# A change to a kernel

A Trainium2 kernel in raw Bass. Each change is traced through the code before it is run; then its result is given, and at the end why.

## The inputs

From the reference program:

~~~python
kernel_name = 'mk_xattn_ffn_d1_seqx_r4_57d4df'
~~~

The reference program's inputs, by name, type and shape:

~~~text
x: float32 [16, 112, 256]
ctx_1024: float32 [16, 375, 256]
mask_BxS2_ik0: int32 [16, 375]
L0_xattn_Wq: float32 [256, 256]
L0_xattn_bq: float32 [256]
L0_xattn_Wk: float32 [256, 256]
L0_xattn_bk: float32 [256]
L0_xattn_Wv: float32 [256, 256]
L0_xattn_bv: float32 [256]
L0_xattn_Wo: float32 [256, 256]
L0_xattn_bo: float32 [256]
L0_ffn_router_w: float32 [256, 8]
L0_ffn_w1: float32 [8, 256, 512]
L0_ffn_w2: float32 [8, 512, 256]
~~~

## The kernel

This version passes the check below. Parts that the changes do not touch are left out, as marked.

~~~python
from contextlib import ExitStack
import concourse.bass as bass
from concourse import mybir
F32 = mybir.dt.float32
F32R = mybir.dt.float32r
I32 = mybir.dt.int32
ALU = mybir.AluOpType
ACT = mybir.ActivationFunctionType
AX = mybir.AxisListType
P = 128
B, S, D = 16, 112, 256
C = 375
CP = C + 1
H, DK = 16, 16
E, F = 8, 512
KD = D // P
KF = F // P
KT = 3
CT = C // KT
PAIRS = H // 2
# ... lines 21 to 23 left out
GB = 4
NG = B // GB
SG = GB * S
# ... lines 27 to 36 left out
R_MASK, R_MAX, ROWS = 96, 98, 100
A1 = 64
VM = A1 + 2 * DK + 1
VW = VM + 1
OW = 2 * DK + 1
# ... lines 42 to 45 left out
N_FILLS = 10
LOOPS = (B - 6) // 2
class Batch:
    def __init__(self, i, off):
        self.i, self.off = i, off
        self.par, self.turn, self.n = off % 2, i + off // 2, 2 * i + off
    def after(self, k):
        return Batch(self.i, self.off + k)
def xattn_moe_kernel(nc, x_rows, x_tiles, ctx_t, mask, wq_t, wk_t, wv_t, wo_t, bq, bk, bv, bo,
                     router_w, w1, w2, out):
    ctx = ExitStack()
    with ctx:
        def sem(name):
            return ctx.enter_context(nc.semaphore(name))
# ... lines 60 to 74 left out
        rw_raw = sb("router_raw", [P, KD, E])
        rwh = sb("router_hi", [P, KD, E], F32R)
        rwl = sb("router_lo", [P, KD, E], F32R)
        bv_b = sb("bv_b", [P, D])
        bo_b = sb("bo_b", [P, D])
        bq_c = sb("bq_c", [P, KD])
        bk_c = sb("bk_c", [P, KD])
        mask_c = sb("mask_c", [2, 2])
        stats = sb("stats", [P, B, 6])
        moments = sb("moments", [P, B, 2])
        std = sb("std", [P, B])
        rstd = sb("rstd", [P, B])
        pos = sb("gate_pos", [P, NT, E])
        eps_c = sb("eps_c", [P, 1])
        w1_raw = sb("w1_raw", [P, KD, F])
        w2_raw = sb("w2_raw", [P, KF, D])
        wraw = [w1_raw[:, 0:2, 0:256], w1_raw[:, 0:2, 256:512], w2_raw[:, 0:2, :], w2_raw[:, 2:4, :]]
# ... lines 92 to 111 left out
        ks = [sb(f"k_stack{p}", [P, PAIRS, CP], F32R) for p in range(2)]
        qs = [sb(f"q_stack{p}", [P, PAIRS, 2 * S], F32R) for p in range(2)]
        vf = sb("v_f32", [CT, KT, D])
        vs = [sb(f"v_stack{p}", [CT, KT, PAIRS, VW], F32R) for p in range(2)]
        q_hl_at = cursor["at"]
        pf = [sb(f"probs_f32{p}", [CT, KT, 4 * S]) for p in range(2)]
        ph = [sb(f"probs_hi{p}", [CT, KT, 4 * S], F32R) for p in range(2)]
        pl = [sb(f"probs_lo{p}", [CT, KT, 4 * S], F32R) for p in range(2)]
        ot_at = cursor["at"]
        ot = [sb(f"out_t{n}", [VM, 4 * S]) for n in range(QUADS)]
        neg_max = sb("neg_max", [S, H])
        mx_h = sb("max_hi", [H, S], F32R)
        mx_l = sb("max_lo", [H, S], F32R)
        rsum = sb("rsum", [S, H])
        ah = sb("attn_rows", [S, D])
        al = sb("attn_rows_by_lo", [S, D])
        attn_end = cursor["at"]
        cursor["at"] = q_hl_at
        qh = [sb(f"q_hi{p}", [P, KD, SG], F32R) for p in range(2)]
        ql = [sb(f"q_lo{p}", [P, KD, SG], F32R) for p in range(2)]
        xr = sb("x_rows_sb", [S, B, D])
        assert cursor["at"] <= ot_at
        cursor["at"] = ot_at
        qf = sb("q_f32", [P, KD, SG])
        assert cursor["at"] <= ot_at + 2 * 4 * S * 4
        cursor["at"] = attn_start
        x2 = sb("x2", [P, NT, D])
        assert cursor["at"] <= attn_start + 6 * KD * CP * 4, "x2 lies where the context's parts were"
# ... lines 140 to 144 left out
        xn2 = sb("xn2", [P, NT, D])
# ... lines 146 to 152 left out
        assert cursor["top"] <= nc.sbuf_usable_end, (cursor, nc.sbuf_usable_end)
        ps = ctx.enter_context(nc.psum_tensor("ps", [P, 8, 512], F32))
        k_scratch = [nc.dram_tensor(f"k_scratch{p}", [KD, H // KD, PARTS, DK, CP], F32).ap() for p in range(2)]
        q_scratch = nc.dram_tensor("q_scratch", [KD, H // KD, PARTS, DK, T], F32).ap()
        aw_in = [sem(f"aw_in{n}") for n in range(4)]
        ctx_in = [sem(f"ctx_in{p}") for p in range(2)]
        k_written = [sem(f"k_written{p}") for p in range(2)]
# ... lines 160 to 167 stand in the diff
            "wh_ready", "wl_ready", "rw_ready"))
        ch_ready, cl_ready, keep_ready, mrow_ready = (sem(n) for n in (
            "ch_ready", "cl_ready", "keep_ready", "mrow_ready"))
        kproj_done, kf_ready, kh_ready, kl_ready = (sem(n) for n in (
            "kproj_done", "kf_ready", "kh_ready", "kl_ready"))
        vproj_done, vf_ready, vh_ready, vl_ready = (sem(n) for n in (
            "vproj_done", "vf_ready", "vh_ready", "vl_ready"))
        smax_done, max_read, maxt_done, mx_ready = (sem(n) for n in (
            "smax_done", "max_read", "maxt_done", "mx_ready"))
        st_done, pf_ready, ph_ready, pl_even, pl_odd, pv_done = (sem(n) for n in (
            "st_done", "pf_ready", "ph_ready", "pl_even", "pl_odd", "pv_done"))
        ot_ready, ott_done, rsum_ready, o_read, an_ready, at_done = (sem(n) for n in (
            "ot_ready", "ott_done", "rsum_ready", "o_read", "an_ready", "at_done"))
        th_ready, tl_ready = (sem(n) for n in (
            "th_ready", "tl_ready"))
        stats_ready, mom_ready, std_ready, rstd_ready, xn_ready = (sem(n) for n in (
            "stats_ready", "mom_ready", "std_ready", "rstd_ready", "xn_ready"))
        xt_done, xh_ready, xl_ready = (sem(n) for n in (
            "xt_done", "xh_ready", "xl_ready"))
        qproj_done, qf_ready, qh_ready, ql_ready = (sem(n) for n in (
            "qproj_done", "qf_ready", "qh_ready", "ql_ready"))
        xb_ready, oproj_done, resid_added, chain_step, xn2_ready = (sem(n) for n in (
            "xb_ready", "oproj_done", "resid_added", "chain_step", "xn2_ready"))
        ft_done, fh_ready, fl_ready, route_done = (sem(n) for n in (
            "ft_done", "fh_ready", "fl_ready", "route_done"))
        logits_read, shifted_ready, gate_exp = (sem(n) for n in (
            "logits_read", "shifted_ready", "gate_exp"))
        ew_ready, h_done, hf_ready, hh_ready, hl_ready = (sem(n) for n in (
            "ew_ready", "h_done", "hf_ready", "hh_ready", "hl_ready"))
        y_done, y_added, out_written = (sem(n) for n in (
            "y_done", "y_added", "out_written"))
        v_rows = vf[:, :, :].rearrange("p k (h a d) -> p (k h) a d", a=2, d=DK)
        def v_part(b, part):
            cols = vs[b.par][:, :, :, :].rearrange("p k h n -> p (k h) n")
            return cols[:, :, DK * part:DK * part + A1 + DK].rearrange(
                "p h (a d) -> p h a d", d=DK)[:, :, 0::A1 // DK, :]
        def group(t, g):
# ... lines 205 to 208 left out
        def has(b):
            return not isinstance(b.n, int) or 0 <= b.n < B
        @block.sync
        def _(sp):
            def load_ctx(b):
                if not early(b, 2):
                    sp.wait_ge(ch_ready, b.n - 1)
                    sp.wait_ge(cl_ready, b.n - 1)
                    sp.wait_ge(keep_ready, b.n - 1)
                for k in range(KD):
                    sp.dma_start(c_raw[b.par][:, k, 0:C], ctx_t[k, :, bass.ds(b.n, 1), :]
                                 .rearrange("p a n -> p (a n)")).then_inc(ctx_in[b.par], 16)
                sp.dma_start(m_raw[b.par][:, 0:C], mask[bass.ds(b.n, 1), :].to_broadcast([P, C]))\
                    .then_inc(ctx_in[b.par], 16)
            def write_keys(b):
                sp.wait_ge(kh_ready, b.n + 1)
                sp.wait_ge(kl_ready, b.n + 1)
                for c, src in enumerate((kh, kh, kl)):
                    for t in range(KD):
                        sp.dma_start(k_scratch[b.par][t, :, c, :, :], src[:, t, :].bitcast(F32))\
                            .then_inc(k_written[b.par], 16)
            def stack_half(b, f):
# ... lines 231 to 234 left out
                pairs = slice(f * PAIRS // 2, (f + 1) * PAIRS // 2)
                sp.dma_start(ks[b.par][0:R_MASK, pairs, :].bitcast(F32),
                             k_scratch[b.par][f].rearrange("(q a) c d n -> (a c d) q n", a=2))\
                    .then_inc(stacked[b.par][f], 16)
                for a in range(2):
                    sp.dma_start(qs[b.par][48 * a:48 * a + 48, pairs, S * a:S * a + S].bitcast(F32),
# ... lines 241 to 243 left out
                sp.dma_start(ks[b.par][R_MASK:R_MASK + 2, pairs, :].bitcast(F32),
                             m_row[b.par][:, :].bitcast(F32).rearrange("p (a n) -> p a n", a=1)
                             .to_broadcast([2, PAIRS // 2, CP])).then_inc(stacked[b.par][f], 16)
            def stack_max(b):
                sp.wait_ge(mx_ready, 2 * (b.n + 1))
                for r, src in ((0, mx_h), (1, mx_l)):
                    sp.dma_start(qs[b.par][R_MAX + r:R_MAX + r + 1, :, :].bitcast(F32)
                                 .rearrange("p q (a n) -> p (q a) n", a=2),
                                 src[:, :].bitcast(F32)).then_inc(mx_stacked[b.par], 16)
            def turn(b):
                if has(b.after(4)):
                    load_ctx(b.after(4))
                if has(b.after(2)):
                    write_keys(b.after(2))
                    stack_half(b.after(2), 0)
                if has(b.after(1)):
                    stack_max(b.after(1))
# ... lines 261 to 297 stand in the diff
                for off in (2, 3):
                    turn(Batch(i, off))
            sp.wait_ge(wh_ready, 4)
            sp.wait_ge(wl_ready, 4)
            sp.dma_start(w1_raw[:, :, :], w1[0].rearrange("k p n -> p k n")).then_inc(ew_in, 16)
            sp.dma_start(w2_raw[:, :, :], w2[0].rearrange("k p n -> p k n")).then_inc(ew_in, 16)
            for b in range(2 + 2 * LOOPS, B):
                turn(Batch(0, b))
            def load_expert(e):
                sp.wait_ge(ew_ready, 4 * e)
                sp.dma_start(w1_raw[:, :, :], w1[bass.ds(e, 1), :, :, :].rearrange("a k p n -> p (a k) n"))\
                    .then_inc(ew_in, 16)
                sp.dma_start(w2_raw[:, :, :], w2[bass.ds(e, 1), :, :, :].rearrange("a k p n -> p (a k) n"))\
                    .then_inc(ew_in, 16)
            sp.wait_ge(vproj_done, 2 * B)
            sp.dma_start(x2[:, :, :], x_tiles.rearrange("n p d -> p n d")).then_inc(x2_in, 16)
# ... lines 314 to 321 left out
        def _(pool):
# ... lines 323 to 325 left out
            last.then_inc(zeros_set, 1)
            pool.memset(eps_c[:, :], LN_EPS)
            pool.memset(ident[:, :], 0.0).then_inc(ident_set, 1)
            pool.wait_ge(ident_set, 1)
            pool.affine_select(out=ident[:, :], in_=ident[:, :], compare_op=ALU.not_equal, fill=1.0, base=0,
                               pattern=[[-1, P]], channel_multiplier=1).then_inc(ident_set, 1)
            pool.wait_ge(ident_set, 2)
            def ctx_low(b):
                pool.wait_ge(ch_ready, b.n + 1)
                pool.tensor_tensor(cl[b.par][:, :, :], c_raw[b.par][:, :, :], ch[b.par][:, :, :].bitcast(F32),
                                   ALU.subtract).then_inc(cl_ready, 1)
            def key_low(b):
                pool.wait_ge(kh_ready, b.n + 1)
                if not early(b, 1):
                    before = b.after(-1)
                    pool.wait_ge(k_written[before.par], 96 * (before.turn + 1))
                pool.tensor_tensor(kl[:, :, :], kf[:, :, :], kh[:, :, :].bitcast(F32), ALU.subtract)\
                    .then_inc(kl_ready, 1)
            def value_low(b):
                pool.wait_ge(vh_ready, b.n + 1)
                heads = [v_part(b, part) for part in range(2)]
                pool.tensor_tensor(heads[1], v_rows, heads[0].bitcast(F32), ALU.subtract).then_inc(vl_ready, 1)
            def probs_low(b, j):
                pool.wait_ge(ph_ready, QUADS * b.n + j + 1)
                pool.tensor_tensor(pl[j % 2][:, :, :], pf[j % 2][:, :, :], ph[j % 2][:, :, :].bitcast(F32),
                                   ALU.subtract).then_inc(pl_odd, 1)
# ... lines 352 to 379 stand in the diff
                if has(b.after(2)):
                    key_low(b.after(2))
                if has(b.after(3)):
                    ctx_low(b.after(3))
                if has(b):
                    probs_low(b, 1)
                if has(b.after(-1)):
                    add_parts(b.after(-1))
                if has(b.after(1)):
                    value_low(b.after(1))
            def split_high(e, par):
                pool.wait_ge(ew_in, 32 * (e + 1))
# ... lines 392 to 395 left out
            def split_low(e, par):
                pool.wait_ge(ew_ready, 4 * e + 2)
                pool.tensor_tensor(w1l[par][:, :, :], w1_raw[:, :, :], w1h[par][:, :, :].bitcast(F32),
                                   ALU.subtract).then_inc(ew_ready, 1)
                pool.tensor_tensor(w2l[par][:, :, :], w2_raw[:, :, :], w2h[par][:, :, :].bitcast(F32),
                                   ALU.subtract).then_inc(ew_ready, 1)
            turn(first)
            turn(first.after(1))
            with pool.Fori(0, LOOPS) as i:
                for off in (2, 3):
                    turn(Batch(i, off))
            turn(Batch(0, B - 4))
            turn(Batch(0, B - 3))
            pool.wait_ge(ql_ready, NG)
            pool.wait_ge(qproj_done, 2 * NG)
            split_high(0, 0)
            turn(Batch(0, B - 2))
            split_low(0, 0)
# ... lines 414 to 420 stand in the diff
                                   bo_b[:, :].rearrange("p (a n) -> p a n", a=1).to_broadcast([P, 2, D]),
                                   ALU.add).then_inc(xb_ready, 1)
            pool.wait_ge(tl_ready, B)
            for e in range(1, E):
                split_high(e, e % 2)
                split_low(e, e % 2)
        @block.scalar
        def _(act):
            def attn_weight(n):
                act.wait_ge(aw_in[n], 16)
                act.copy(wh[:, n, :, :], wraw[n]).then_inc(wh_ready, 1)
            def ctx_high(b):
                act.wait_ge(ctx_in[b.par], 48 * (b.turn + 1))
                if early(b, 2):
                    act.wait_ge(zeros_set, 1)
                else:
                    act.wait_ge(vproj_done, 2 * (b.n - 1))
                act.copy(ch[b.par][:, :, :], c_raw[b.par][:, :, :]).then_inc(ch_ready, 1)
            def key_high(b):
                act.wait_ge(kf_ready, 2 * (b.n + 1))
                if not early(b, 1):
                    before = b.after(-1)
                    act.wait_ge(k_written[before.par], 96 * (before.turn + 1))
                act.copy(kh[:, :, :], kf[:, :, :]).then_inc(kh_ready, 1)
            def value_high(b):
                act.wait_ge(vf_ready, 2 * (b.n + 1))
                if not early(b, 2):
                    act.wait_ge(pv_done, QUADS * (b.n - 1))
                act.copy(v_part(b, 0), v_rows).then_inc(vh_ready, 1)
# ... lines 450 to 453 left out
            def exps(b, j):
# ... lines 455 to 458 left out
                src = ps[0:CT, BK_ST:BK_ST + KT, 0:4 * S]
                act.activation(pf[j % 2][:, :, :], src, ACT.Exp).then_inc(pf_ready, 1)
                if again:
                    act.wait_ge(pv_done, QUADS * b.n + j - 1)
                act.activation(ph[j % 2][:, :, :], src, ACT.Exp).then_inc(ph_ready, 1)
            def out_copy(b, j):
                act.wait_ge(pv_done, QUADS * b.n + j + 1)
# ... lines 466 to 482 stand in the diff
                    act.wait_ge(qproj_done, 2 * (g - 1))
                act.copy(xh[g % 2][:, :, :], ps[:, 0:2, 0:SG]).then_inc(xh_ready, 1)
            def q_high(g):
                act.wait_ge(qf_ready, 2 * (g + 1))
# ... lines 487 to 502 stand in the diff
                if has(b):
                    exps(b, 0)
                if has(b.after(-1)):
                    out_copy(b.after(-1), 2)
                if has(b.after(2)):
                    key_high(b.after(2))
# ... lines 509 to 512 left out
                if has(b.after(3)):
                    ctx_high(b.after(3))
# ... lines 515 to 517 left out
                if has(b.after(1)):
                    value_high(b.after(1))
# ... lines 520 to 526 left out
            with act.Fori(0, LOOPS) as i:
                for off in (2, 3):
                    turn(Batch(i, off))
            for b in range(2 + 2 * LOOPS, B + 1):
                turn(Batch(0, b))
            def flat_high(g):
                act.wait_ge(ft_done, g + 1)
                act.copy(group(fh, g), ps[:, BK_T + g % 2, :].rearrange("p (k n) -> p k n", k=KD))\
# ... lines 535 to 555 left out
        def _(dve):
            def attn_weight_low(n):
                dve.wait_ge(wh_ready, n + 1)
                dve.tensor_tensor(wl[:, n, :, :], wraw[n], wh[:, n, :, :].bitcast(F32), ALU.subtract)\
                    .then_inc(wl_ready, 1)
            def masks(b):
                dve.wait_ge(ctx_in[b.par], 48 * (b.turn + 1))
                if early(b, 2):
                    dve.wait_ge(zeros_set, 1)
                else:
                    dve.wait_ge(stacked[b.par][1], 64 * b.turn)
                dve.tensor_scalar(keep[b.par][:, :], m_raw[b.par][:, :], 0.0, None, ALU.not_equal)\
                    .then_inc(keep_ready, 1)
                dve.wait_ge(keep_ready, b.n + 1)
                dve.tensor_scalar(m_row[b.par][:, :], keep[b.par][0:2, :], mask_c[:, 0:1], mask_c[:, 1:2],
                                  ALU.mult, ALU.add).then_inc(mrow_ready, 1)
            def keys(b):
                for t in range(KD):
                    dve.wait_ge(kproj_done, 2 * b.n + t + 1)
                    if t == 0 and not early(b, 1):
                        dve.wait_ge(kl_ready, b.n)
                    dve.scalar_tensor_tensor(out=kf[:, t, :], in0=ps[:, BK_KV + t, 0:CP], scalar=bk_c[:, t:t + 1],
                                             in1=keep[b.par][:, :], op0=ALU.add, op1=ALU.mult)\
                        .then_inc(kf_ready, 1)
            def values(b):
                if not early(b, 1):
                    dve.wait_ge(vl_ready, b.n)
                dve.wait_ge(vproj_done, 2 * b.n + 1)
                dve.tensor_tensor(vf[:, 0:2, :], ps[0:CT, BK_KV, :].rearrange("p (k n) -> p k n", k=2),
                                  bv_b[0:CT, :].rearrange("p (a n) -> p a n", a=1).to_broadcast([CT, 2, D]),
                                  ALU.add).then_inc(vf_ready, 1)
                dve.wait_ge(vproj_done, 2 * b.n + 2)
                dve.tensor_tensor(vf[:, 2, :], ps[0:CT, BK_KV + 1, 0:D], bv_b[0:CT, :], ALU.add)\
                    .then_inc(vf_ready, 1)
            def attn_low(b):
                dve.wait_ge(th_ready, b.n + 1)
                col = bass.ds(S * b.n, S)
                dve.tensor_tensor(tl[:, :, col], ps[:, BK_AT, 0:KD * S].rearrange("p (k n) -> p k n", k=KD),
                                  th[:, :, col].bitcast(F32), ALU.subtract).then_inc(tl_ready, 1)
            def max_rows(b):
                dve.wait_ge(maxt_done, b.n + 1)
                if not early(b, 1):
                    before = b.after(-1)
                    dve.wait_ge(mx_stacked[before.par], 32 * (before.turn + 1))
                dve.tensor_copy(mx_h[:, :], ps[0:H, BK_MAX, 0:S]).then_inc(mx_ready, 1)
                dve.wait_ge(mx_ready, 2 * b.n + 1)
                dve.tensor_tensor(mx_l[:, :], ps[0:H, BK_MAX, 0:S], mx_h[:, :].bitcast(F32), ALU.subtract)\
                    .then_inc(mx_ready, 1)
            def maxima(b, heads):
                for h in heads:
                    dve.wait_ge(smax_done, H * b.n + h + 1)
                    if h == 0 and not early(b, 1):
                        dve.wait_ge(maxt_done, b.n)
                    dve.tensor_reduce(neg_max[:, h:h + 1], ps[0:S, BK_MAX + h % 2, 0:CP], AX.X, ALU.max,
                                      negate=True).then_inc(max_read, 1)
            def probs_low(b, j):
                dve.wait_ge(ph_ready, QUADS * b.n + j + 1)
                dve.tensor_tensor(pl[j % 2][:, :, :], pf[j % 2][:, :, :], ph[j % 2][:, :, :].bitcast(F32),
                                  ALU.subtract).then_inc(pl_even, 1)
            def normalise(b):
                dve.wait_ge(ott_done, b.n + 1)
                o = ps[0:S, BK_KV:BK_KV + 2, 0:8 * OW].rearrange("p k (h d) -> p k h d", h=8)
                r = rsum[:, :].rearrange("p (k h) -> p k h", k=2)
                dve.reciprocal(r, o[:, :, :, 2 * DK]).then_inc(rsum_ready, 1)
# ... lines 620 to 622 left out
                wide = rsum[:, :].rearrange("p (k h a) -> p k h a", k=2, a=1).to_broadcast([S, 2, 8, DK])
                for part, dst in ((0, ah), (1, al)):
                    dve.tensor_tensor(dst[:, :].rearrange("p (h k d) -> p k h d", k=2, h=8),
                                      o[:, :, :, DK * part:DK * (part + 1)], wide, ALU.mult).then_inc(o_read, 1)
            first = Batch(0, 0)
            dve.memset(mask_c[:, 0:1], -NEG_LO)
            dve.memset(mask_c[:, 1:2], NEG_LO).then_inc(const_set, 1)
            dve.wait_ge(const_set, 1)
            dve.memset(mask_c[0:1, 0:1], -NEG_HI)
            for e in range(E):
# ... lines 633 to 656 stand in the diff
            def x_low(g):
                dve.wait_ge(xh_ready, g + 1)
                dve.tensor_tensor(xl[g % 2][:, :, :], ps[:, 0:2, 0:SG], xh[g % 2][:, :, :].bitcast(F32),
                                  ALU.subtract).then_inc(xl_ready, 1)
            def queries(g):
                for t in range(KD):
                    dve.wait_ge(qproj_done, 2 * g + t + 1)
                    if g and t == 0:
# ... lines 665 to 691 stand in the diff
                    maxima(after, range(0, 4))
                    values(after)
                    maxima(after, range(4, 10))
                if has(b):
                    probs_low(b, 0)
                if has(after):
                    maxima(after, range(10, 12))
                if has(b.after(3)):
                    masks(b.after(3))
                if has(before):
                    normalise(before)
                if has(after):
                    maxima(after, range(12, H))
                    max_rows(after)
                if has(b):
                    probs_low(b, 2)
                if has(b.after(3)):
                    keys(b.after(3))
# ... lines 710 to 713 left out
            with dve.Fori(0, LOOPS) as i:
                for off in (2, 3):
                    turn(Batch(i, off))
            for b in range(2 + 2 * LOOPS, B + 1):
                turn(Batch(0, b))
# ... lines 719 to 730 left out
            def row_stats(g):
                dve.wait_ge(resid_added, g + 1)
                for n in (2 * g, 2 * g + 1):
                    last = dve.bn_stats(st2[:, n, :], x2[:, n, :])
# ... lines 735 to 757 left out
            def flat_low(g):
                dve.wait_ge(fh_ready, g + 1)
                dve.tensor_tensor(group(fl, g), ps[:, BK_T + g % 2, :].rearrange("p (k n) -> p k n", k=KD),
                                  group(fh, g).bitcast(F32), ALU.subtract).then_inc(fl_ready, 1)
# ... lines 762 to 795 left out
            def h_low(s, par):
                dve.wait_ge(hh_ready, s + 1)
                dve.tensor_tensor(hl[par][:, :, :], hf[par][:, :, :], hh[par][:, :, :].bitcast(F32),
                                  ALU.subtract).then_inc(hl_ready, 1)
# ... lines 800 to 835 left out
        def _(pe):
            def product(o, terms):
                for n, (lhs, rhs) in enumerate(terms):
                    last = pe.matmul(o, lhs, rhs, start=n == 0, stop=n == len(terms) - 1)
                return last
            def project_keys(b):
                pe.wait_ge(ch_ready, b.n + 1)
                pe.wait_ge(cl_ready, b.n + 1)
                if early(b, 4):
                    if b.n:
                        pe.wait_ge(*{1: (vf_ready, 2), 2: (kf_ready, 4), 3: (vf_ready, 4)}[b.n])
                else:
                    pe.wait_ge(o_read, 2 * (b.n - 3))
                for t in range(KD):
                    m = slice(t * P, (t + 1) * P)
                    product(ps[:, BK_KV + t, 0:CP],
                            [(w[:, 0, k, m], c[b.par][:, k, :]) for k in range(KD)
                             for w, c in ((wh, ch), (wl, ch), (wh, cl))]).then_inc(kproj_done, 1)
            def project_values(b, k3):
                if k3 == 0:
                    if early(b, 1):
                        pe.wait_ge(kf_ready, 2)
                    elif has(b.after(1)):
                        pe.wait_ge(kf_ready, 2 * (b.n + 2))
                    else:
# ... lines 861 to 867 stand in the diff
            def head_scores(b, heads):
                for h in heads:
                    if h % HALF == 0:
                        pe.wait_ge(stacked[b.par][h // HALF], 64 * (b.turn + 1))
                    if h >= 2:
                        pe.wait_ge(max_read, H * b.n + h - 1)
                    elif h == 0 and not early(b, 1):
                        pe.wait_ge(mx_ready, 2 * b.n)
                    elif h == 1 and not early(b, 3):
                        pe.wait_ge(tl_ready, b.n - 2)
                    pe.matmul(ps[0:S, BK_MAX + h % 2, 0:CP],
                              qs[b.par][0:R_MAX, h // 2, S * (h % 2):S * (h % 2) + S],
                              ks[b.par][0:R_MAX, h // 2, :], start=True, stop=True).then_inc(smax_done, 1)
            def max_transpose(b):
                pe.wait_ge(max_read, H * (b.n + 1))
                pe.transpose(ps[0:H, BK_MAX, 0:S], neg_max[:, :], ident[0:S, 0:S]).then_inc(maxt_done, 1)
            def quad_scores(b, j):
# ... lines 885 to 888 left out
                for k3 in range(KT):
                    for q in range(2):
                        last = pe.matmul(ps[0:CT, BK_ST + k3, 2 * S * q:2 * S * (q + 1)],
                                         ks[b.par][0:ROWS, 2 * j + q, k3 * CT:(k3 + 1) * CT],
                                         qs[b.par][0:ROWS, 2 * j + q, :], start=True, stop=True)
                last.then_inc(st_done, 1)
            def quad_outputs(b, j):
                pe.wait_ge((pl_even, pl_odd)[j % 2], 2 * b.n + j // 2 + 1)
                if j == 0:
                    pe.wait_ge(vl_ready, b.n + 1)
                if not (early(b, 1) and j < 1):
                    pe.wait_ge(ot_ready, QUADS * b.n + j)
                for q in range(2):
                    cols = slice(2 * S * q, 2 * S * (q + 1))
                    last = product(ps[0:VM, BK_OUT, cols],
                                   [(vs[b.par][:, k3, 2 * j + q, 0:VM], part[j % 2][:, k3, cols])
                                    for k3 in range(KT) for part in (ph, pl)])
# ... lines 906 to 925 left out
            def turn(b):
# ... lines 927 to 931 left out
                if has(after):
                    head_scores(after, range(0, 2))
                    project_values(after, 0)
                    head_scores(after, range(2, 3))
                    project_values(after, 1)
                    head_scores(after, range(3, 4))
                    project_values(after, 2)
                    head_scores(after, range(4, 5))
# ... lines 940 to 943 left out
                if has(after):
                    head_scores(after, range(5, 10))
                if has(b):
                    quad_scores(b, 2)
                if has(after):
                    head_scores(after, range(10, 12))
# ... lines 950 to 953 left out
                if has(after):
                    head_scores(after, range(12, H))
                if has(b):
                    quad_scores(b, 3)
                if has(after):
                    max_transpose(after)
                if has(b):
                    quad_outputs(b, 1)
                if has(b.after(3)):
                    project_keys(b.after(3))
# ... lines 964 to 975 stand in the diff
                    pe.wait_ge(ident_set, 2)
                else:
                    pe.wait_ge(xl_ready, g)
                for k in range(KD):
                    for b in range(GB):
                        last = pe.transpose(ps[:, k, S * b:S * (b + 1)], xr[:, GB * g + b, k * P:(k + 1) * P],
# ... lines 982 to 1005 stand in the diff
                for off in (2, 3):
                    turn(Batch(i, off))
            for b in range(2 + 2 * LOOPS, B + 1):
                turn(Batch(0, b))
            def project_output(g):
                for a in range(2):
                    m = slice((2 * g + a) * P, (2 * g + a + 1) * P)
                    last = product(ps[:, g, D * a:D * (a + 1)],
# ... lines 1014 to 1025 left out
            def route(g):
                pe.wait_ge(fl_ready, g + 1)
                for n in (2 * g, 2 * g + 1):
                    m = slice(n * P, (n + 1) * P)
# ... lines 1030 to 1034 left out
            def hidden(s, g, par, wpar, e):
# ... lines 1036 to 1039 left out
                m = slice(g * TG, (g + 1) * TG)
                for f in range(KF):
                    c = slice(f * P, (f + 1) * P)
# ... lines 1043 to 1058 left out
            pe.wait_ge(wl_ready, 4)
            pe.wait_ge(th_ready, B)
            pe.wait_ge(tl_ready, B)
# ... lines 1062 to 1114 left out
~~~

## The check

Each version is built for the chip and then run in the instruction-level simulator with its race detector on. The run must end, and the outputs must be finite and agree with the reference within bounds. A version can fail by a data race, a semaphore race, a deadlock, NaN or inf, wrong values, a read of memory that it has not written, or a refusal by the build. The simulator fills memory that was never written with NaN and refuses most reads of bytes that still belong to an earlier tile.

## Change 1, to the kernel above

~~~diff
--- before.py
+++ after.py
@@ -160,8 +160,8 @@
         stacked = [[sem(f"stacked{p}_{f}") for f in range(2)] for p in range(2)]
         mx_stacked = [sem(f"mx_stacked{p}") for p in range(2)]
         q_written = [sem(f"q_written{p}") for p in range(2)]
-        bias_in, xr_in, x2_in, rw_in, ew_in = (sem(n) for n in (
-            "bias_in", "xr_in", "x2_in", "rw_in", "ew_in"))
+        bias_in, vo_bias_in, xr_in, x2_in, rw_in, ew_in = (sem(n) for n in (
+            "bias_in", "vo_bias_in", "xr_in", "x2_in", "rw_in", "ew_in"))
         zeros_set, const_set, ident_set, filled = (sem(n) for n in (
             "zeros_set", "const_set", "ident_set", "filled"))
         wh_ready, wl_ready, rw_ready = (sem(n) for n in (
@@ -261,37 +261,50 @@
                 if has(b.after(2)):
                     stack_half(b.after(2), 1)
             first = Batch(0, 0)
-            sp.dma_start(wraw[0], wk_t.rearrange("k p n -> p k n")).then_inc(aw_in[0], 16)
-            sp.wait_ge(zeros_set, 1)
-            load_ctx(first)
-            sp.dma_start(xr[:, :, :], x_rows.rearrange("b s d -> s b d")).then_inc(xr_in, 16)
-            sp.dma_start(wraw[1], wv_t.rearrange("k p n -> p k n")).then_inc(aw_in[1], 16)
-            sp.dma_start(bk_c[:, :], bk).then_inc(bias_in, 16)
-            sp.dma_start(bv_b[:, :], bv.to_broadcast([P, D])).then_inc(bias_in, 16)
-            sp.dma_start(bq_c[:, :], bq).then_inc(bias_in, 16)
-            load_ctx(first.after(1))
-            sp.dma_start(wraw[2], wq_t.rearrange("k p n -> p k n")).then_inc(aw_in[2], 16)
-            sp.dma_start(wraw[3], wo_t.rearrange("k p n -> p k n")).then_inc(aw_in[3], 16)
-            sp.dma_start(bo_b[:, :], bo.to_broadcast([P, D])).then_inc(bias_in, 16)
-            sp.dma_start(rw_raw[:, :, :], router_w.rearrange("k p n -> p k n")).then_inc(rw_in, 16)
-            write_keys(first)
-            load_ctx(first.after(2))
-            write_keys(first.after(1))
-            load_ctx(first.after(3))
-            for g in range(NG):
+            def load_rows(group):
+                sp.dma_start(xr[:, group, :], x_rows[group].rearrange("b s d -> s b d")).then_inc(xr_in, 16)
+            def load_weight(n, w):
+                sp.dma_start(wraw[n], w.rearrange("k p n -> p k n")).then_inc(aw_in[n], 16)
+            def write_queries(g):
                 sp.wait_ge(qh_ready, g + 1)
                 sp.wait_ge(ql_ready, g + 1)
                 for c, src in enumerate((qh, ql, qh)):
                     for t in range(KD):
                         sp.dma_start(q_scratch[t, :, c, :, SG * g:SG * g + SG],
                                      src[g % 2][:, t, :].bitcast(F32)).then_inc(q_written[g % 2], 16)
+            second = first.after(1)
+            load_weight(0, wk_t)
+            sp.wait_ge(zeros_set, 1)
+            load_ctx(first)
+            load_rows(slice(0, GB))
+            sp.dma_start(bk_c[:, :], bk).then_inc(bias_in, 16)
+            sp.dma_start(bq_c[:, :], bq).then_inc(bias_in, 16)
+            load_weight(1, wq_t)
+            load_rows(slice(GB, B))
+            load_weight(2, wv_t)
+            sp.dma_start(bv_b[:, :], bv.to_broadcast([P, D])).then_inc(vo_bias_in, 16)
+            load_ctx(second)
+            load_weight(3, wo_t)
+            sp.dma_start(bo_b[:, :], bo.to_broadcast([P, D])).then_inc(vo_bias_in, 16)
+            sp.dma_start(rw_raw[:, :, :], router_w.rearrange("k p n -> p k n")).then_inc(rw_in, 16)
+            write_keys(first)
+            write_queries(0)
+            sp.wait_ge(q_written[0], 96)
+            sp.wait_ge(filled, 3)
+            for f in range(2):
+                stack_half(first, f)
+            load_ctx(first.after(2))
+            write_keys(second)
+            write_queries(1)
+            load_ctx(first.after(3))
             sp.wait_ge(filled, N_FILLS)
+            for f in range(2):
+                stack_half(second, f)
+            write_queries(2)
+            stack_max(first)
+            write_queries(3)
             for p in range(2):
                 sp.wait_ge(q_written[p], 96 * NG // 2)
-            for b in (first, first.after(1)):
-                for f in range(2):
-                    stack_half(b, f)
-            stack_max(first)
             turn(first)
             turn(first.after(1))
             with sp.Fori(0, LOOPS) as i:
@@ -352,28 +365,41 @@
             def add_parts(b):
                 pool.wait_ge(o_read, 2 * (b.n + 1))
                 pool.tensor_tensor(ah[:, :], ah[:, :], al[:, :], ALU.add).then_inc(an_ready, 1)
+            def query_low(g):
+                pool.wait_ge(qh_ready, g + 1)
+                if g >= 2:
+                    pool.wait_ge(q_written[g % 2], 96)
+                pool.tensor_tensor(ql[g % 2][:, :, :], qf[:, :, :], qh[g % 2][:, :, :].bitcast(F32), ALU.subtract)\
+                    .then_inc(ql_ready, 1)
+            fills = [(ks[0][R_MASK:ROWS, :, :], 1.0), (qs[0][0:R_MASK, :, :], 0.0), (qs[0][R_MASK:ROWS, :, :], 1.0),
+                     (vs[0][:, :, :, OW - 1::A1], 1.0), (vs[0][:, :, :, OW:A1], 0.0),
+                     (ks[1][R_MASK:ROWS, :, :], 1.0), (qs[1][0:R_MASK, :, :], 0.0), (qs[1][R_MASK:ROWS, :, :], 1.0),
+                     (vs[1][:, :, :, OW - 1::A1], 1.0), (vs[1][:, :, :, OW:A1], 0.0)]
+            assert len(fills) == N_FILLS
+            def fill(numbers):
+                for n in numbers:
+                    what, value = fills[n]
+                    pool.memset(what.bitcast(F32), value).then_inc(filled, 1)
+                    pool.wait_ge(filled, n + 1)
             first = Batch(0, 0)
+            second = first.after(1)
+            fill(range(0, 2))
             ctx_low(first)
             pool.wait_ge(cl_ready, 1)
-            fills = [(vs[p][:, :, :, OW - 1::A1], 1.0) for p in range(2)]
-            fills += [(vs[p][:, :, :, OW:A1], 0.0) for p in range(2)]
-            fills += [(ks[p][R_MASK:ROWS, :, :], 1.0) for p in range(2)]
-            fills += [(qs[p][0:R_MASK, :, :], 0.0) for p in range(2)]
-            fills += [(qs[p][R_MASK:ROWS, :, :], 1.0) for p in range(2)]
-            assert len(fills) == N_FILLS
-            for n, (what, value) in enumerate(fills):
-                if n == 2:
-                    ctx_low(first.after(1))
-                    pool.wait_ge(cl_ready, 2)
-                if n == 4:
-                    key_low(first)
-                    value_low(first)
-                    pool.wait_ge(kl_ready, 1)
-                    pool.wait_ge(vl_ready, 1)
-                pool.memset(what.bitcast(F32), value).then_inc(filled, 1)
-                pool.wait_ge(filled, n + 1)
-            key_low(first.after(1))
+            fill(range(2, 5))
+            key_low(first)
+            ctx_low(second)
+            query_low(0)
+            pool.wait_ge(ql_ready, 1)
+            fill(range(5, 8))
+            value_low(first)
+            pool.wait_ge(vl_ready, 1)
+            fill(range(8, N_FILLS))
+            key_low(second)
+            query_low(1)
+            query_low(2)
             ctx_low(first.after(2))
+            query_low(3)
             def turn(b):
                 if has(b.after(-1)):
                     probs_low(b.after(-1), 3)
@@ -414,7 +440,7 @@
             turn(Batch(0, B - 1))
             turn(Batch(0, B))
             pool.wait_ge(x2_in, 16)
-            pool.wait_ge(bias_in, 64)
+            pool.wait_ge(vo_bias_in, 32)
             for g in range(NTG):
                 pair = slice(2 * g, 2 * g + 2)
                 pool.tensor_tensor(x2[:, pair, :], x2[:, pair, :],
@@ -466,17 +492,13 @@
                 if j == 0 and not early(b, 1):
                     act.wait_ge(ott_done, b.n)
                 act.copy(ot[j][:, :], ps[0:VM, BK_OUT, 0:4 * S]).then_inc(ot_ready, 1)
-            attn_weight(0)
-            first = Batch(0, 0)
-            ctx_high(first)
-            attn_weight(1)
-            ctx_high(first.after(1))
-            attn_weight(2)
-            act.wait_ge(mom_ready, B)
-            act.wait_ge(ident_set, 1)
-            act.activation(std[0:S, :], moments[0:S, :, 1], ACT.Sqrt, bias=eps_c[0:S, :]).then_inc(std_ready, 1)
-            key_high(first)
-            value_high(first)
+            def x_std(g):
+                act.wait_ge(mom_ready, GB * (g + 1))
+                if g == 0:
+                    act.wait_ge(ident_set, 1)
+                cols = slice(GB * g, GB * (g + 1))
+                act.activation(std[0:S, cols], moments[0:S, cols, 1], ACT.Sqrt, bias=eps_c[0:S, :])\
+                    .then_inc(std_ready, 1)
             def x_high(g):
                 act.wait_ge(xt_done, g + 1)
                 if g >= 2:
@@ -487,16 +509,32 @@
                 if g >= 2:
                     act.wait_ge(q_written[g % 2], 96)
                 act.copy(qh[g % 2][:, :, :], qf[:, :, :]).then_inc(qh_ready, 1)
+            first = Batch(0, 0)
+            second = first.after(1)
+            attn_weight(0)
+            ctx_high(first)
+            x_std(0)
+            attn_weight(1)
             x_high(0)
-            key_high(first.after(1))
-            for g in range(NG):
-                if g + 1 < NG:
-                    x_high(g + 1)
-                q_high(g)
+            key_high(first)
+            x_std(1)
+            ctx_high(second)
+            attn_weight(2)
+            q_high(0)
+            x_high(1)
+            x_std(2)
+            value_high(first)
+            key_high(second)
+            q_high(1)
+            x_high(2)
+            x_std(3)
+            q_high(2)
+            x_high(3)
+            ctx_high(first.after(2))
+            q_high(3)
             attn_weight(3)
             act.wait_ge(rw_in, 16)
             act.copy(rwh[:, :, :], rw_raw[:, :, :]).then_inc(rw_ready, 1)
-            ctx_high(first.after(2))
             for p in range(2):
                 act.wait_ge(q_written[p], 96 * NG // 2)
             def turn(b):
@@ -633,24 +671,18 @@
                 dve.memset(pos[:, :, e:e + 1], float(E - e))
             dve.memset(mask_c[0:1, 1:2], NEG_HI).then_inc(const_set, 1)
             dve.wait_ge(const_set, 2)
-            attn_weight_low(0)
-            masks(first)
-            attn_weight_low(1)
-            dve.wait_ge(bias_in, 64)
-            dve.wait_ge(xr_in, 16)
-            for b in range(B):
-                dve.bn_stats(stats[0:S, b, :], xr[:, b, :]).then_inc(stats_ready, 1)
-            for b in range(B):
-                dve.wait_ge(stats_ready, b + 1)
-                dve.bn_aggr(moments[0:S, b, :], stats[0:S, b, :]).then_inc(mom_ready, 1)
-            keys(first)
-            values(first)
-            masks(first.after(1))
-            attn_weight_low(2)
-            dve.wait_ge(std_ready, 1)
-            dve.reciprocal(rstd[0:S, :], std[0:S, :]).then_inc(rstd_ready, 1)
-            dve.wait_ge(rstd_ready, 1)
+            def x_stats(g):
+                dve.wait_ge(xr_in, 16 if g == 0 else 32)
+                for b in range(GB * g, GB * (g + 1)):
+                    dve.bn_stats(stats[0:S, b, :], xr[:, b, :]).then_inc(stats_ready, 1)
+                for b in range(GB * g, GB * (g + 1)):
+                    dve.wait_ge(stats_ready, b + 1)
+                    dve.bn_aggr(moments[0:S, b, :], stats[0:S, b, :]).then_inc(mom_ready, 1)
             def normalise_x(g):
+                dve.wait_ge(std_ready, g + 1)
+                cols = slice(GB * g, GB * (g + 1))
+                dve.reciprocal(rstd[0:S, cols], std[0:S, cols]).then_inc(rstd_ready, 1)
+                dve.wait_ge(rstd_ready, g + 1)
                 for b in range(GB * g, GB * (g + 1)):
                     dve.tensor_scalar(xr[:, b, :], xr[:, b, :], moments[0:S, b, 0:1], rstd[0:S, b:b + 1],
                                       ALU.subtract, ALU.mult).then_inc(xn_ready, 1)
@@ -665,27 +697,42 @@
                         dve.wait_ge(ql_ready, g)
                     dve.tensor_scalar(qf[:, t, :], ps[:, (2, BK_OUT)[t], 0:SG], bq_c[:, t:t + 1], DK ** -0.5,
                                       ALU.add, ALU.mult).then_inc(qf_ready, 1)
-                dve.wait_ge(qh_ready, g + 1)
-                dve.tensor_tensor(ql[g % 2][:, :, :], qf[:, :, :], qh[g % 2][:, :, :].bitcast(F32), ALU.subtract)\
-                    .then_inc(ql_ready, 1)
+            second, third = first.after(1), first.after(2)
+            attn_weight_low(0)
+            x_stats(0)
+            masks(first)
             normalise_x(0)
+            dve.wait_ge(bias_in, 32)
+            keys(first)
+            attn_weight_low(1)
             x_low(0)
-            keys(first.after(1))
+            x_stats(1)
             normalise_x(1)
-            for g in range(NG):
-                if g + 1 < NG:
-                    x_low(g + 1)
-                if g + 2 < NG:
-                    normalise_x(g + 2)
-                queries(g)
+            queries(0)
+            attn_weight_low(2)
+            x_low(1)
+            dve.wait_ge(vo_bias_in, 32)
+            values(first)
+            x_stats(2)
+            normalise_x(2)
+            masks(second)
+            keys(second)
+            queries(1)
+            x_low(2)
+            maxima(first, range(0, 8))
+            x_stats(3)
+            normalise_x(3)
+            queries(2)
+            x_low(3)
+            maxima(first, range(8, H))
+            max_rows(first)
+            queries(3)
+            masks(third)
+            keys(third)
             attn_weight_low(3)
             dve.wait_ge(rw_ready, 1)
             dve.tensor_tensor(rwl[:, :, :], rw_raw[:, :, :], rwh[:, :, :].bitcast(F32), ALU.subtract)\
                 .then_inc(rw_ready, 1)
-            masks(first.after(2))
-            keys(first.after(2))
-            maxima(first, range(H))
-            max_rows(first)
             def turn(b):
                 after, before = b.after(1), b.after(-1)
                 if has(after):
@@ -861,7 +908,7 @@
                         pe.wait_ge(o_read, 2 * (b.n - 2))
                 m = slice(k3 * CT, (k3 + 1) * CT)
                 last = product(ps[0:CT, BK_KV + k3 // 2, D * (k3 % 2):D * (k3 % 2) + D],
-                               [(c[b.par][:, k, m], w[:, 1, k, :]) for k in range(KD)
+                               [(c[b.par][:, k, m], w[:, 2, k, :]) for k in range(KD)
                                 for w, c in ((wh, ch), (wh, cl), (wl, ch))])
                 if k3 != 0:
                     last.then_inc(vproj_done, 1)
@@ -964,12 +1011,6 @@
                 if has(before):
                     attn_transpose(before)
             first = Batch(0, 0)
-            pe.wait_ge(wl_ready, 1)
-            project_keys(first)
-            pe.wait_ge(wl_ready, 2)
-            for k3 in range(KT):
-                project_values(first, k3)
-            project_keys(first.after(1))
             def x_transpose(g):
                 pe.wait_ge(xn_ready, GB * (g + 1))
                 if g == 0:
@@ -982,24 +1023,35 @@
                                             ident[0:S, 0:S])
                 last.then_inc(xt_done, 1)
             def project_queries(g):
-                pe.wait_ge(wl_ready, 3)
+                pe.wait_ge(wl_ready, 2)
                 pe.wait_ge(xl_ready, g + 1)
                 for t in range(KD):
                     if g >= 1:
                         pe.wait_ge(qf_ready, 2 * g - 1 + t)
                     m = slice(t * P, (t + 1) * P)
                     product(ps[:, (2, BK_OUT)[t], 0:SG],
-                            [(w[:, 2, k, m], x[g % 2][:, k, :]) for k in range(KD)
+                            [(w[:, 1, k, m], x[g % 2][:, k, :]) for k in range(KD)
                              for w, x in ((wh, xh), (wl, xh), (wh, xl))]).then_inc(qproj_done, 1)
+            pe.wait_ge(wl_ready, 1)
+            project_keys(first)
             x_transpose(0)
-            for g in range(NG):
-                if g + 1 < NG:
-                    x_transpose(g + 1)
-                project_queries(g)
+            project_queries(0)
+            x_transpose(1)
+            pe.wait_ge(wl_ready, 3)
+            for k3 in range(KT):
+                project_values(first, k3)
+            project_keys(first.after(1))
+            project_queries(1)
+            x_transpose(2)
+            pe.wait_ge(filled, 3)
+            head_scores(first, range(0, 8))
+            project_queries(2)
+            x_transpose(3)
+            head_scores(first, range(8, H))
+            max_transpose(first)
+            project_queries(3)
             project_keys(first.after(2))
             pe.wait_ge(filled, N_FILLS)
-            head_scores(first, range(H))
-            max_transpose(first)
             turn(first)
             turn(first.after(1))
             with pe.Fori(0, LOOPS) as i:
~~~

### Trace

1. Hunks in order.
- Names: `vo_bias_in` is added beside `bias_in`.
- SP: `xr` is loaded in two parts. Weight slots 1 and 2 swap (wq, wv). Query writes and batch 0/1 stacking interleave.
- Pool: `query_low` is new (`ql`, `qf`), and the fills are reordered.
- Pool tail: `bias_in, 64` becomes `vo_bias_in, 32`.
- ACT: `x_std(g)` per group, with a new prologue order.
- DVE: `x_stats(g)`, per-group reciprocal, the subtraction into `ql` removed, new order, maxima of batch 0 in two parts.
- PE: weight index 1 for queries and 2 for values, new order, `head_scores(first)` split 0..7 and 8..15.

2. Biases. `bk` and `bq` raise `bias_in` to 32. `bv` and `bo` raise `vo_bias_in` to 32. DVE waits `bias_in, 32` before `keys(first)` and `vo_bias_in, 32` before `values(first)`. Each wait asks for the full sum of its two DMAs, so no partial mixture can satisfy it. `queries` follows the first wait and reads `bq_c`. The Pool tail reads `bo_b` after 32. Both semaphores are sound.

3. `xr_in`. SP issues `load_rows(slice(0, GB))` with `.then_inc(xr_in, 16)`. It then issues two bias loads, `load_weight(1, wq_t)`, and `load_rows(slice(GB, B))` with the same increment. Does SP wait on anything between them? `load_rows` and `load_weight` hold only a `dma_start`, and the bias lines are bare `dma_start` calls. The last wait before both is `zeros_set`, inside `load_ctx(first)` none for an early batch. Both row loads can therefore be in flight together.

4. The reader is `dve.wait_ge(xr_in, 16 if g == 0 else 32)`. For g=0 the threshold is 16, but the total from both DMAs is 32. The Trainium skill's page "DMA: Bandwidth & Descriptors" says that a DMA's engines post their increments independently, that completion is not FIFO per issuing engine, and that two in-flight DMAs sharing one semaphore let a wait pass before the first has landed. Example: 12 increments from rows 0..3 and 4 from rows 4..15 give 16. DVE then runs `bn_stats` on `xr[:, 0, :]` with part of the group missing. Before the change there was one DMA and one threshold of 16.

5. Could another line hold the second load behind the first's completion? Nothing on SP depends on DVE's `xr` read, and `zeros_set` was passed earlier. No printed line does it. For g=1..3 the wait of 32 is the complete sum. The fault is confined to `x_stats(0)`.

6. Do other shared semaphores have the same shape?
- `ctx_in[0]`: 48 for batch 0. Batch 2's load waits `ch_ready, 1`, and ACT had waited for 48. Ordered.
- `q_written[0]`: group 2's writes wait `qh_ready, 3`, and `q_high(2)` waits `q_written[0], 96`. Ordered. The same chain holds for index 1 with `q_high(3)`.
- `k_written`: each parity receives one batch in the prologue.
- `filled`: Pool waits after every increment.

7. Weight slots. Slot 1 holds wq, and `project_queries` uses `w[:, 1, k, m]` after `wl_ready, 2`. Slot 2 holds wv, and values use `w[:, 2, k, :]` after PE's `wl_ready, 3`. DVE makes the low parts in order 0, 1, 2, each after `wh_ready, n + 1`. The indices agree.

8. Fills. Fills 0..2 are `ks[0]` rows 96..99, `qs[0]` rows 0..95 and `qs[0]` rows 96..99. SP waits `filled, 3` before `stack_half(first, f)`, and PE waits it before head scores. Row writes by stacking thus come after the memsets. Batch 1 stacking waits `N_FILLS`. The `vs` fills cover columns 32, 33..63 and repeats of 32 by 64, while `value_high` writes 0..15 and 64..79 and `value_low` 16..31 and 80..95: disjoint.

9. `ql` on Pool. `query_low(g)` waits `qh_ready, g + 1` and, from g=2, `q_written[g % 2], 96`. `qh` written implies that `qf_ready` was met. DVE `queries(g)` waits `ql_ready, g` before overwriting `qf`, and that also covers ACT's read. All operands are SBUF, legal for Pool.

10. Per-group statistics. `x_std(g)` waits `mom_ready, 4(g+1)`. The reciprocal waits `std_ready, g + 1`, and `normalise_x` waits `rstd_ready, g + 1`. `eps_c` is set before `ident_set` 1 in Pool code, and ACT's wait for it is kept at g=0.

11. Is there a cycle? PE `project_queries(1)` needs `xl_ready` 2, and DVE does `x_low(1)` before `values(first)`. ACT `key_high(second)` needs DVE `keys(second)`, which follows `x_stats(2)` and `normalise_x(2)`, and ACT's `x_std(2)` precedes it. `maxima(first, range(0, 8))` needs SP's first stacking, which needs `ql_ready` 1 and `filled` 3, both early on Pool. `queries(2)` needs `ql_ready` 2, from Pool after `key_low(second)`, which ACT feeds earlier. `query_low(2)` precedes `ctx_low(first.after(2))`; that one needs ACT's third `ctx_high`, placed before `q_high(3)`. `queries(3)` needs `ql_ready` 3, already supplied. SP's `stack_max(first)` needs `max_rows(first)`, which needs nothing from `write_queries(3)`. No cycle appears in the printed lines.

12. PSUM. x transposes use banks 0..1. Group g waits `xl_ready, g`, and each low copy follows the high one. `project_keys(first.after(1))` waits `vf_ready` 2 and the third waits `kf_ready` 4, both kept. The numbers of `BK_MAX`, `BK_ST` and `BK_OUT` are left out, so overlap of early head scores with queries cannot be settled here.

13. Weighing. The order of waits, fills, weights and `ql` holds. The one certain defect is structural: `xr_in, 16` can be met by increments of either row load. It is met at the first `x_stats(0)`, near the start of the run. The stale read is its possible consequence, while the ambiguous wait exists on every schedule. The forecast is a semaphore race on `xr_in`.

Verdict before the run: it fails with a semaphore race (chance of passing: 10 in 100).

### Result

The version failed with a semaphore race.

~~~text
SemaphoreRace: DVE (I-1492) waits for semaphore $118 xr_in >= 16, which can be met by SP (I-162) (incremented it to 16) and also by SP (I-166) (incremented it to 32): on hardware the wait may pass after either.
~~~

## Trying a fix

Step 4 found it: I-162 and I-166 are the two `load_rows` copies, and `xr_in >= 16` on $118 is the group-0 wait of `x_stats`. Counting each copy on its own semaphore repairs it, without making SP wait before the loads queued between them.

~~~diff
--- before.py
+++ after.py
@@ -161,6 +161,6 @@
         mx_stacked = [sem(f"mx_stacked{p}") for p in range(2)]
         q_written = [sem(f"q_written{p}") for p in range(2)]
-        bias_in, vo_bias_in, xr_in, x2_in, rw_in, ew_in = (sem(n) for n in (
-            "bias_in", "vo_bias_in", "xr_in", "x2_in", "rw_in", "ew_in"))
+        bias_in, vo_bias_in, xr_in, xr_rest_in, x2_in, rw_in, ew_in = (sem(n) for n in (
+            "bias_in", "vo_bias_in", "xr_in", "xr_rest_in", "x2_in", "rw_in", "ew_in"))
         zeros_set, const_set, ident_set, filled = (sem(n) for n in (
             "zeros_set", "const_set", "ident_set", "filled"))
@@ -262,6 +262,6 @@
                     stack_half(b.after(2), 1)
             first = Batch(0, 0)
-            def load_rows(group):
-                sp.dma_start(xr[:, group, :], x_rows[group].rearrange("b s d -> s b d")).then_inc(xr_in, 16)
+            def load_rows(group, landed):
+                sp.dma_start(xr[:, group, :], x_rows[group].rearrange("b s d -> s b d")).then_inc(landed, 16)
             def load_weight(n, w):
                 sp.dma_start(wraw[n], w.rearrange("k p n -> p k n")).then_inc(aw_in[n], 16)
@@ -277,9 +277,9 @@
             sp.wait_ge(zeros_set, 1)
             load_ctx(first)
-            load_rows(slice(0, GB))
+            load_rows(slice(0, GB), xr_in)
             sp.dma_start(bk_c[:, :], bk).then_inc(bias_in, 16)
             sp.dma_start(bq_c[:, :], bq).then_inc(bias_in, 16)
             load_weight(1, wq_t)
-            load_rows(slice(GB, B))
+            load_rows(slice(GB, B), xr_rest_in)
             load_weight(2, wv_t)
             sp.dma_start(bv_b[:, :], bv.to_broadcast([P, D])).then_inc(vo_bias_in, 16)
@@ -673,5 +673,5 @@
             dve.wait_ge(const_set, 2)
             def x_stats(g):
-                dve.wait_ge(xr_in, 16 if g == 0 else 32)
+                dve.wait_ge(xr_in if g == 0 else xr_rest_in, 16)
                 for b in range(GB * g, GB * (g + 1)):
                     dve.bn_stats(stats[0:S, b, :], xr[:, b, :]).then_inc(stats_ready, 1)
~~~

Each semaphore now has one DMA and a wait for its full 16, so no other increment can meet either wait. Groups 1 to 3 read only rows of the second copy. One semaphore is added. The larger risk is a fault hidden behind this one in the new order, such as a PSUM bank shared by early scores and queries. A pass is likely. Chance of passing: 80 in 100.

The patched version failed with a data race.

~~~text
PsumBankConflict: PSUM bank conflict (core 0): PE WRITE(ps) and the earlier DVE READ(ps) both use PSUM bank 2, partitions 0-31, and nothing orders them: the earlier instruction is DVE instruction #106 and engine PE is only synchronized with DVE instructions through #105. Two engines may not access one 2048-byte PSUM bank within the same 32-partition quadrant at the same time, reads included and whether or not their bytes overlap (here partitions 0-127 on DVE and 0-124 on PE): the bank is one single-ported RAM per partition and the hardware does not arbitrate. On trn2 the NEFF runs to completion and NRT reports TRAINIUM_NC_ERROR_TYPE_PSUM_COLLISION (NRT_EXEC_COMPLETED_WITH_ERR, code 1004), a colliding read can return corrupted data and a colliding Activation or DVE write is mostly dropped; measured for every pairing of a PE write, an Activation read or write and a DVE read or write in one block, clean across quadrants and across banks. Order the two with a semaphore wait, or put them on different banks. (neuron-cc's scheduler fences such pairs, in a pass concourse does not run; Tile s
~~~

### A second try, on top of the first

The `xr_in` race is gone; the run shows a fault it hid. Counting DVE's data instructions from its memsets, #105 is the second of `max_rows(first)` and #106 is `queries(3)` with `t` 0, which reads bank 2 on 128 partitions. The PE write covers partitions 0-124, `CT` = 125 rows: most likely `quad_scores(first, 0)`, if the left-out `BK_ST` range includes bank 2. Its left-out wait is likely on `stack_max(first)`, hence on `mx_ready` 2, which is #105. The change moved `maxima` and `max_rows` ahead of `queries(3)`, so that chain no longer covers the read. PE must wait for all `2 * NG` counts of `qf_ready`, before `turn(first)`; this covers the `BK_OUT` read too. The message is cut after its advice.

~~~diff
--- before.py
+++ after.py
@@ -1053,4 +1053,5 @@
             project_keys(first.after(2))
             pe.wait_ge(filled, N_FILLS)
+            pe.wait_ge(qf_ready, 2 * NG)
             turn(first)
             turn(first.after(1))
~~~

`qf_ready` rises twice per group, so 8 means that both reads of `queries(3)` are over before any write of `turn(first)`. The wait cannot close a cycle: `max_transpose(first)` and `project_queries(3)` stand before it on PE, and `query_low(2)` needs nothing later from PE. The remaining risk is another fault further on, in the left-out lines or the SBUF regions that overlap. A pass is likely. Chance of passing: 88 in 100.

The patched version passed the check.

The pass confirms both patches together; the patched version was not run on a chip. The wait cures the bank-2 conflict. That `quad_scores(first, 0)` is the writer, and what it waits for, stays a guess at left-out lines. A count of 7 would cover the bank-2 read. The eighth also holds `turn(first)` for the `BK_OUT` read, which the `pl_even` wait in `quad_outputs` already orders before that write.

## Why change 1 failed

Two rules decide the case. With two DMAs in flight on one semaphore, a count below their full sum does not show that the first has landed: by the Trainium skill's page "DMA: Bandwidth & Descriptors", their engines post increments independently. Before the change there was one row load and one wait for its full 16.

The second rule is in the skill's page "PSUM — Partial Sum Buffer": two engines must not access one bank in the same 32-partition quadrant at once, reads included. A wait on an earlier DVE instruction does not order a later DVE read. Before the change `max_rows(first)` came after the `for g in range(NG)` loop of `queries(g)`, so a wait that descended from it covered every query read.

By the DMA page a chip could be harmed too by the first fault: `bn_stats` could read `xr` before its data landed. That was not run.

The trace in hindsight. The forecast was right, with the right cause: steps 3 and 4 decided it, and step 5 confined it to `x_stats(0)`. Step 5 is false in "Nothing on SP depends on DVE's `xr` read": `write_queries(0)` waits `ql_ready, 1`, which descends from that read. It is issued after both row loads, so it does not order them and the finding stands.

Step 12 left the bank overlap open because the bank constants are not printed, and it asked only about the early head scores. The first try's run showed a conflict in bank 2 with DVE's query read. Step 13's "The order of waits, fills, weights and `ql` holds" is therefore false for the waits: PE lacked one on `qf_ready` before `turn(first)`. The patched version ran to its end, so it met no deadlock, as step 11 expected of the printed lines.

To carry over. When several DMAs raise one semaphore, as after a split, check each wait below the full sum: unless the later DMA is issued only after the earlier one's completion was waited for, the partial threshold does not identify the first. When an instruction moves ahead of another on its engine, check which waits elsewhere relied on it coming last.
